# A change to a kernel

A Trainium2 kernel in raw Bass. Each change is traced through the code before it is run; then its result is given, and at the end why.

## The inputs

The reference program's inputs, by name, type and shape:

~~~text
x: float32 [8, 256, 128]
ctx_512: float32 [8, 64, 64]
L0_xattn_Wq: float32 [128, 128]
L0_xattn_bq: float32 [128]
L0_xattn_Wk: float32 [64, 128]
L0_xattn_bk: float32 [128]
L0_xattn_Wv: float32 [64, 128]
L0_xattn_bv: float32 [128]
L0_xattn_Wo: float32 [128, 128]
L0_xattn_bo: float32 [128]
L0_ffn_Wg: float32 [8, 128, 512]
L0_ffn_Wu: float32 [8, 128, 512]
L0_ffn_Wd: float32 [8, 512, 128]
~~~

## The kernel

This version passes the check below. Parts that the changes do not touch are left out, as marked.

~~~python
from contextlib import ExitStack
import concourse.bass as bass
from concourse import mybir
from concourse.alu_op_type import AluOpType as ALU
F32 = mybir.dt.float32
BF16 = mybir.dt.bfloat16
F16 = mybir.dt.float16
I32 = mybir.dt.int32
F32R = mybir.dt.float32r
ACT = mybir.ActivationFunctionType
AX = mybir.AxisListType
P = 128
# ... lines 13 to 15 left out
def build(nc, x, ctx_in, Wq, bq, Wk, bk, Wv, bv, Wo, bo, Wg, Wu, Wd, out):
    B, LQ, D = x.shape
    _, LK, DC = ctx_in.shape
    E, _, F = Wg.shape
    H = 16
    DH = D // H
    SCALE = float(DH) ** -0.5
    T = LQ // P
    NT = B * T
    R = 4
    J = H // R
    PAIRS = H // 2
    VC = 2 * DH + 2
    CB = 512 // LQ
    NC = B // CB
# ... lines 31 to 35 left out
    with ExitStack() as es:
# ... lines 37 to 44 left out
        wv_sb = sb("wv_sb", [DC + 1, D])
        wo_sb = sb("wo_sb", [P, D])
# ... lines 47 to 54 left out
        ident = sb("ident", [P, P])
        k_mask = sb("k_mask", [P, J])
        ones3 = sb("ones3", [3, P])
        half_c = sb("half_c", [P, 4])
        silu_c = sb("silu_c", [P, 4])
        bqs = sb("bqs", [P, 1])
        stats = sb("stats", [P, NT, 6])
        mv = sb("mv", [P, NT, 2])
        rstd = sb("rstd", [P, NT])
        vare = sb("vare", [P, NT])
        xn = sb("xn", [P, 8, D])
        xnT = [sb(f"xnT{i}", [P, CH]) for i in range(2)]
        xbo = x_sb
        x1 = x_sb
        xh = sb("xh", [P, NC, CH], F16)
        xl = sb("xl", [P, NC, CH], F16)
        ctxT = sb("ctxT", [DC + 1, B, 2, LK])
        q_hi = sb("q_hi", [P, B - CB, LQ], F32R)
        q_lo = sb("q_lo", [P, B - CB, LQ], F32R)
        q_all = w16[:, :, :, :].rearrange("p m e f -> p (m e f)").bitcast(F32R)[:, 0:R * (B - CB) * LQ].rearrange(
            "p (r b q) -> p r b q", r=R, b=B - CB)
        k_rows = sb("k_rows", [P, R, B, LK], F32R)
        v_res = sb("v_res", [P, B, PAIRS, DH])
        v_part = [sb(f"v_part{n}", [P, B, PAIRS, VC], BF16) for n in range(3)]
        q_op = sb("q_op", [P, 2, R, LQ], F32R)
        k_op = [sb(f"k_op{i}", [P, R, J * LK], F32R) for i in range(2)]
        nmax = [sb(f"nmax{i}", [P, 2, T, J]) for i in range(2)]
        nmax_parts = [sb(f"nmax_parts{i}", [P, 2, T, 32]) for i in range(2)]
        prob = [sb(f"prob{i}", [P, 4, LQ]) for i in range(2)]
        p_hi = [sb(f"p_hi{i}", [P, 4, LQ], F16) for i in range(2)]
        p_lo = [sb(f"p_lo{i}", [P, 4, LQ], F16) for i in range(2)]
        rsum = sb("rsum", [P, T, PAIRS, 2])
        o_sb = sb("o_sb", [P, T, H, DH])
        oT = sb("oT", [P, LQ])
        wmaxe = sb("wmaxe", [P, 3, E])
# ... lines 90 to 96 left out
        hh = [p_hi[i // 2][:, 2 * (i % 2):2 * (i % 2) + 2, :].rearrange("p r q -> p (r q)") for i in range(4)]
        hl = [p_lo[i // 2][:, 2 * (i % 2):2 * (i % 2) + 2, :].rearrange("p r q -> p (r q)") for i in range(4)]
        yT = v_res[:, :, :, :].rearrange("p b r d -> p (b r d)")
# ... lines 100 to 106 stand in the diff
        U = 2 * B
        s_x = [sem(f"x_loaded{c}") for c in range(NC)]
        s_bo, s_rep = sem("bo_loaded"), sem("weight_columns_repeated")
        s_wsc = sem("weights_scaled")
        s_wme = sem("expert_weight_max")
        s_qall = [sem(f"query_rows_loaded{c}") for c in range(1, NC)]
        s_ctx, s_wq, s_small = sem("ctx_loaded"), sem("wq_loaded"), sem("small_loaded")
        s_w = [sem(f"ffn_weights_loaded{n}") for n in range(E // 2)]
        s_ident, s_cst, s_pset, s_vset, s_mask = (sem("identity_set"), sem("constants_set"), sem("operands_cleared"), sem("ones_set"),
                                                  sem("mask_set"))
        s_bq_ps, s_bqr, s_wv, s_wo = sem("bq_in_psum"), sem("bq_loaded"), sem("wv_loaded"), sem("wo_loaded")
        s_ctxT_ps, s_ctxT, s_kT_ps, s_v_ps = sem("ctxT_in_psum"), sem("ctxT_copied"), sem("kT_in_psum"), sem("v_in_psum")
        s_kh, s_kl = sem("k_hi_ready"), sem("k_lo_ready")
# ... lines 120 to 124 left out
        s_qop = [[sem(f"q_operand_loaded{i}_{h}") for h in range(2)] for i in range(2)]
# ... lines 126 to 128 left out
        s_st_ps, s_p, s_ph, s_pl = sem("shifted_in_psum"), sem("prob_ready"), sem("prob_hi"), sem("prob_lo")
        s_o_ps, s_rs, s_o = sem("out_in_psum"), sem("sums_inverted"), sem("out_normed")
        s_oT_ps, s_oT, s_wo_ps, s_x1 = sem("oT_in_psum"), sem("oT_copied"), sem("wo_in_psum"), sem("x1_ready")
        s_wmax, s_wmT_ps, s_wm1, s_wd = sem("weight_max"), sem("weight_maxT_in_psum"), sem("weight_max_all"), sem("weight_max_diag")
        s_wb_ps, s_fac = sem("weight_max_in_psum"), sem("factors")
        s_wh, s_wl = sem("weights_hi"), sem("weights_lo")
        s_st2, s_mv2, s_ve2, s_rstd2, s_xn2 = sem("ln2_stats"), sem("ln2_mean_var"), sem("ln2_var_eps"), sem("ln2_rstd"), sem("ln2_rows")
# ... lines 136 to 208 left out
        def _(pool):
# ... lines 210 to 213 left out
            pool.memset(half_c[:, :], -0.5).then_inc(s_cst, 1)
# ... lines 215 to 220 left out
            def root(c):
                pool.wait_ge(s_ve, c + 1)
                pool.tensor_tensor(rstd[:, 4 * c:4 * c + 4], vare[:, 4 * c:4 * c + 4], half_c[:, :], ALU.pow).then_inc(s_rstd, 1)
            def add_bo(c):
                pool.wait_ge(s_xn, 4 * c + 4)
                pool.tensor_tensor(xbo[:, 4 * c:4 * c + 4, :], x_sb[:, 4 * c:4 * c + 4, :],
                                   bo_sb[:, :].unsqueeze(1).to_broadcast([P, 4, D]), ALU.add).then_inc(s_xbo, 1)
            for c in range(NC):
                root(c)
            pool.wait_ge(s_bo, 16)
            for c in range(NC):
                add_bo(c)
            def prob_low(u, h, reuse):
                pool.wait_ge(s_ph, u + 1)
                if reuse:
                    pool.wait_ge(s_o_ps, u - 1)
                pool.tensor_tensor(p_lo[h][:, :, :], prob[h][:, :, :], p_hi[h][:, :, :], ALU.subtract).then_inc(s_pl, 1)
            def key_operand(u, b, i, h):
                pool.wait_ge(s_st_ps, u - 3)
                pool.tensor_tensor(k_op[i][:, 2 * h:2 * h + 2, :].rearrange("p r (j k) -> p r j k", j=J),
                                   k_rows[:, 2 * h:2 * h + 2, bass.ds(b, 1), :].bitcast(F32).to_broadcast([P, 2, J, LK]),
                                   k_mask[:, :].unsqueeze(1).unsqueeze(3).to_broadcast([P, 2, J, LK]), ALU.mult).then_inc(s_kop, 1)
            for u in range(4):
                prob_low(u, u % 2, u >= 2)
            pool.wait_ge(s_kop, 8)
            with pool.Fori(1, U // 4 - 1) as n:
                for v in range(4):
                    prob_low(n * 4 + v, v % 2, True)
                    key_operand(n * 4 + (v + 4), n * 2 + (v // 2 + 2), v // 2, v % 2)
            prob_low(U - 4, 0, True)
            def root2(c):
                pool.wait_ge(s_ve2, c + 1)
                pool.tensor_tensor(rstd[:, 4 * c:4 * c + 4], vare[:, 4 * c:4 * c + 4], half_c[:, :], ALU.pow).then_inc(s_rstd2, 1)
            def weights_low(e):
                for m in range(3):
                    pool.wait_ge(s_wh, e * 3 + (m + 1))
                    pool.tensor_tensor(w16[:, 3 + m, bass.ds(e, 1), :], w32[:, m, bass.ds(e, 1), :], w16[:, m, bass.ds(e, 1), :],
                                       ALU.subtract).then_inc(s_wl, 1)
# ... lines 259 to 270 stand in the diff
            nc.scalar.activation(silu_c[:, :], half_c[:, :], ACT.Exp).then_inc(s_table, 1)
            act.wait_ge(s_ctxT_ps, 1)
            for m in range(2):
                nc.scalar.copy(ctxT[0:DC, :, m, :], ps[0:DC, 7, :].rearrange("p (b k) -> p b k", k=LK)).then_inc(s_ctxT, 1)
            act.wait_ge(s_wq, 16)
            nc.scalar.mul(w_op[:, :, :, :], wq_sb[:, :].rearrange("p (r a d) -> p r a d", r=R, a=1).to_broadcast([P, R, 3, 32]), SCALE).then_inc(s_bqs, 1)
            def key_high(r):
# ... lines 278 to 280 left out
                nc.scalar.copy(k_rows[0:3 * 32, r, :, :], ps[0:3 * 32, r, :].rearrange("p (b k) -> p b k", k=LK)).then_inc(s_kh, 1)
            def rows_T(c):
                act.wait_ge(s_xnT_ps, c + 1)
                nc.scalar.copy(xnT[c % 2][:, :], ps[:, XT_BANK[c], :]).then_inc(s_xnT, 1)
            def query_high(c):
                act.wait_ge(s_q_ps, R + c)
                nc.scalar.activation(q_hi[:, CB * (c - 1):CB * c, :], ps[:, Q_BANK[R + c - 1], :].rearrange("p (b q) -> p b q", q=LQ),
                                     ACT.Identity, bias=bqs[:, 0:1]).then_inc(s_qh, 1)
            def first_query_high(r):
                act.wait_ge(s_q_ps, r + 1)
                nc.scalar.activation(q_op[0:3 * 32, :, r, :], ps[0:3 * 32, Q_BANK[r], :].rearrange("p (b q) -> p b q", q=LQ),
# ... lines 292 to 294 left out
            nc.scalar.mul(bq_op[0:3 * 32, :], ps[0:3 * 32, 4, 0:R], SCALE).then_inc(s_bqs, 1)
            key_high(1)
            rows_T(0)
            nc.scalar.mul(bqs[:, :], bq_sb[:, :], SCALE).then_inc(s_bqs, 1)
            act.wait_ge(s_bqs, 2)
            nc.scalar.mul(wq_sb[:, :], wq_sb[:, :], SCALE).then_inc(s_bqs, 1)
            key_high(2)
            key_high(3)
            act.wait_ge(s_bqs, 4)
            for r in range(R):
                first_query_high(r)
            rows_T(1)
            act.wait_ge(s_v_ps, 1)
            act.wait_ge(s_pset, 4)
            for n in range(2):
                for j in range(2):
                    half = slice(LK * j, LK * j + LK)
                    nc.scalar.copy(v_part[0][half, 4 * n:4 * n + 4, :, DH * j:DH * j + DH].rearrange("p b r d -> p (b r) d"),
                                   ps[half, 2 + n, :].rearrange("p (r j d) -> p r j d", j=2, d=DH)[:, :, j, :]).then_inc(s_v1, 1)
            query_high(1)
            rows_T(2)
            query_high(2)
            act.wait_ge(s_vr, 4)
            for j in range(2):
                half = slice(LK * j, LK * j + LK)
                nc.scalar.copy(v_part[1][half, :, :, DH * j:DH * j + DH].rearrange("p b r d -> p (b r) d"),
                               v_res[half, :, :, :].rearrange("p b r d -> p (b r) d")).then_inc(s_v2, 1)
            def shift_rows(u, i, h):
                act.wait_ge(s_nmT_ps, u + 1)
                nc.scalar.copy(q_op[3 * 32:P, i, 2 * h:2 * h + 2, :],
                               ps[0:32, 2 * h, :].rearrange("p (r q) -> p r q", r=2)).then_inc(s_nmT, 1)
            shift_rows(0, 0, 0)
            rows_T(3)
            query_high(3)
            def exps(u, h, reuse):
                act.wait_ge(s_st_ps, u + 1)
                if reuse:
                    act.wait_ge(s_pl, u - 1)
                nc.scalar.activation(prob[h][:, :, :], ps[:, ST_BANK:ST_BANK + 2, :].rearrange("p r (t q) -> p (r t) q", t=2),
                                     ACT.Exp).then_inc(s_p, 1)
            def high_part(u, h, reuse):
                act.wait_ge(s_p, u + 1)
# ... lines 337 to 351 stand in the diff
                nc.scalar.activation(xh[:, c, :], ps[:, X2_BANK[c], :], ACT.Copy, scale=X_SCALE).then_inc(s_xh, 1)
            for u in range(4):
                slot(u, u // 2, u, u)
# ... lines 355 to 375 stand in the diff
            def high(i, u):
                act.wait_ge(s_h, i + 1)
                nc.scalar.copy(hh[u], h32[u]).then_inc(s_hh, 1)
            def body(e, fresh, split=False):
                for u in range(FT):
                    i = e * FT + u
# ... lines 382 to 387 stand in the diff
                        high(i - 1, (u - 1) % 4)
# ... lines 389 to 404 stand in the diff
        @block.vector
        def _(dve):
            nc.vector.memset(ctxT[DC:DC + 1, :, :, :], 1.0).then_inc(s_vset, 1)
            nc.vector.memset(ones3[:, :], 1.0).then_inc(s_vset, 1)
            dve.wait_ge(s_ident, 1)
            nc.vector.tensor_copy(ident_op[:, :, :, :], ident[:, :].rearrange("p (r a d) -> p r a d", r=R, a=1).to_broadcast([P, R, 3, 32])).then_inc(s_rep, 1)
            nc.vector.tensor_reduce(k_mask[0:3 * 32, :], ident[0:3 * 32, :].rearrange("p (a j d) -> p j a d", j=J, d=DH), AX.XY, ALU.add).then_inc(s_mask, 1)
            nc.vector.tensor_reduce(k_mask[3 * 32:P, :], ident[3 * 32:P, :].rearrange("p (n c) -> p c n", c=J), AX.X, ALU.add).then_inc(s_mask, 1)
            def norm_stats(c):
# ... lines 414 to 416 left out
                for t in range(4 * c, 4 * c + 4):
                    dve.wait_ge(s_st, t + 1)
                    nc.vector.bn_aggr(mv[:, t, :], stats[:, t, :]).then_inc(s_mv, 1)
                dve.wait_ge(s_mv, 4 * c + 4)
                nc.vector.tensor_scalar(vare[:, 4 * c:4 * c + 4], mv[:, 4 * c:4 * c + 4, 1], EPS, None, ALU.add).then_inc(s_ve, 1)
            def norm_rows(c):
# ... lines 423 to 425 left out
                for t in range(4 * c, 4 * c + 4):
                    nc.vector.tensor_scalar(xn[:, t % 8, :], x_sb[:, t, :], mv[:, t, 0:1], rstd[:, t:t + 1], ALU.subtract, ALU.mult).then_inc(s_xn, 1)
            def key_low(r):
                dve.wait_ge(s_kh, r + 1)
                nc.vector.tensor_tensor(k_rows[64:96, r, :, :], ps[64:96, r, :].rearrange("p (b k) -> p b k", k=LK),
                                        k_rows[64:96, r, :, :].bitcast(F32), ALU.subtract).then_inc(s_kl, 1)
# ... lines 432 to 436 left out
            def query_low(c):
                dve.wait_ge(s_qh, R + c)
                nc.vector.scalar_tensor_tensor(out=q_lo[:, CB * (c - 1):CB * c, :], in0=ps[:, Q_BANK[R + c - 1], :].rearrange("p (b q) -> p b q", q=LQ),
                                               scalar=bqs[:, 0:1], in1=q_hi[:, CB * (c - 1):CB * c, :].bitcast(F32),
                                               op0=ALU.add, op1=ALU.subtract).then_inc(s_ql, 1)
            def key_operand(u, b, i, h, reuse):
                if reuse:
                    dve.wait_ge(s_st_ps, u - 3)
                nc.vector.tensor_tensor(k_op[i][:, 2 * h:2 * h + 2, :].rearrange("p r (j k) -> p r j k", j=J),
                                        k_rows[:, 2 * h:2 * h + 2, bass.ds(b, 1), :].bitcast(F32).to_broadcast([P, 2, J, LK]),
                                        k_mask[:, :].unsqueeze(1).unsqueeze(3).to_broadcast([P, 2, J, LK]), ALU.mult).then_inc(s_kop, 1)
            def value_residue():
                dve.wait_ge(s_v1, 4)
                for n in range(2):
                    for j in range(2):
                        half = slice(LK * j, LK * j + LK)
                        nc.vector.tensor_tensor(v_res[half, 4 * n:4 * n + 4, :, :].rearrange("p b r d -> p (b r) d"),
                                                ps[half, 2 + n, :].rearrange("p (r j d) -> p r j d", j=2, d=DH)[:, :, j, :],
                                                v_part[0][half, 4 * n:4 * n + 4, :, DH * j:DH * j + DH].rearrange("p b r d -> p (b r) d"),
                                                ALU.subtract).then_inc(s_vr, 1)
            def value_last():
                dve.wait_ge(s_v2, 2)
                for j in range(2):
                    half = slice(LK * j, LK * j + LK)
                    nc.vector.tensor_tensor(v_part[2][half, :, :, DH * j:DH * j + DH].rearrange("p b r d -> p (b r) d"),
                                            v_res[half, :, :, :].rearrange("p b r d -> p (b r) d"),
                                            v_part[1][half, :, :, DH * j:DH * j + DH].rearrange("p b r d -> p (b r) d"),
                                            ALU.subtract).then_inc(s_v3, 1)
            def row_max(u, h):
                dve.wait_ge(s_s_ps, u + 1)
                nc.vector.tensor_reduce(nmax[h][:, :, :, :], ps[:, 2 * h:2 * h + 2, :].rearrange("p r (t j k) -> p (r t j) k", t=T, j=J),
                                        AX.X, ALU.max, negate=True).then_inc(s_nm, 1)
                dve.wait_ge(s_nm, u + 1)
                hi, lo = nmax_parts[h][:, :, :, 0:J], nmax_parts[h][:, :, :, J:2 * J]
# ... lines 471 to 488 stand in the diff
            def weights_low0():
                for m in range(3):
                    dve.wait_ge(s_wh, m + 1)
                    nc.vector.tensor_tensor(w16[:, 3 + m, 0, :], w32[:, m, 0, :], w16[:, m, 0, :], ALU.subtract).then_inc(s_wl, 1)
            def norm2(c):
                dve.wait_ge(s_x1, CB * (c + 1))
                for t in range(4):
                    nc.vector.bn_stats(stats[:, t, :], x1[:, c * 4 + t, :]).then_inc(s_st2, 1)
                dve.wait_ge(s_st2, c * 4 + 4)
                for t in range(4):
                    nc.vector.bn_aggr(mv[:, t, :], stats[:, t, :]).then_inc(s_mv2, 1)
                dve.wait_ge(s_mv2, c * 4 + 4)
                nc.vector.tensor_scalar(vare[:, 4 * c:4 * c + 4], mv[:, 0:4, 1], EPS, None, ALU.add).then_inc(s_ve2, 1)
                if c > 0:
                    dve.wait_ge(s_x2_ps, c)
            def norm2_rows(c):
                dve.wait_ge(s_rstd2, c + 1)
                for t in range(4):
                    nc.vector.tensor_scalar(xn[:, t, :], x1[:, c * 4 + t, :], mv[:, t, 0:1], rstd[:, c * 4 + t:c * 4 + t + 1],
                                            ALU.subtract, ALU.mult).then_inc(s_xn2, 1)
            def rows_low(c):
                dve.wait_ge(s_xh, c + 1)
                nc.vector.scalar_tensor_tensor(out=xl[:, c, :], in0=ps[:, X2_BANK[c], :], scalar=X_SCALE,
                                               in1=xh[:, c, :], op0=ALU.mult, op1=ALU.subtract).then_inc(s_xl, 1)
            def weights_max(e):
# ... lines 514 to 527 stand in the diff
            dve.wait_ge(s_pset, 4)
            for j in range(2):
# ... lines 530 to 539 left out
            dve.wait_ge(s_kl, R)
            key_operand(0, 0, 0, 0, False)
# ... lines 542 to 544 left out
            key_operand(1, 0, 0, 1, False)
# ... lines 546 to 549 left out
            row_max(0, 0)
# ... lines 551 to 553 left out
            row_max(1, 1)
            query_low(2)
            value_last()
            query_low(3)
            key_operand(2, 1, 1, 0, False)
            key_operand(3, 1, 1, 1, False)
            for n in range(E // 2):
# ... lines 561 to 581 stand in the diff
            dve.wait_ge(s_wm1, 1)
            nc.vector.tensor_scalar(wmaxd[:, 0:3], ident[0:3, 0:3], wmaxd[:, 3:4], None, ALU.mult).then_inc(s_wd, 1)
            dve.wait_ge(s_wb_ps, 1)
            nc.vector.tensor_scalar(wmax[:, :], ps[:, 0, LQ:LQ + 3], 1e-30, 1e30, ALU.max, ALU.min).then_inc(s_wm1, 1)
            dve.wait_ge(s_wm1, 2)
            nc.vector.tensor_scalar(wexp[:, :].bitcast(I32), wmax[:, :].bitcast(I32), 0x7F800000, None, ALU.bitwise_and).then_inc(s_wm1, 1)
            dve.wait_ge(s_wm1, 3)
            nc.vector.reciprocal(fac[:, 4:7], wexp[:, :]).then_inc(s_wm1, 1)
            dve.wait_ge(s_wm1, 4)
            nc.vector.tensor_scalar(wscale[:, :], fac[:, 4:7], W_TOP, None, ALU.mult).then_inc(s_wm1, 1)
            nc.vector.tensor_scalar(fac[:, 0:1], wexp[:, 0:1], 1.0 / (W_TOP * X_SCALE), None, ALU.mult).then_inc(s_wm1, 1)
            nc.vector.tensor_scalar(fac[:, 1:2], fac[:, 4:5], 0.5 / (W_TOP * X_SCALE), None, ALU.mult).then_inc(s_wm1, 1)
            nc.vector.tensor_scalar(fac[:, 3:4], wexp[:, 0:1], wexp[:, 1:2], 2.0 / W_TOP, ALU.mult, ALU.mult).then_inc(s_wm1, 1)
            dve.wait_ge(s_wm1, 8)
            nc.vector.tensor_scalar(fac[:, 2:3], fac[:, 3:4], wexp[:, 2:3], None, ALU.mult).then_inc(s_fac, 1)
# ... lines 597 to 607 stand in the diff
                nc.vector.scalar_tensor_tensor(out=h32[u], in0=ps[:, 2 + u % 2, :], scalar=fac[:, 1:2],
                                               in1=sg[u], op0=ALU.mult, op1=ALU.mult).then_inc(s_h, 1)
            def low(i, u):
                dve.wait_ge(s_hh, i + 1)
                nc.vector.tensor_tensor(hl[u], h32[u], hh[u], ALU.subtract).then_inc(s_hl, 1)
            def y_out(c):
                dve.wait_ge(s_d, (c + 1) * (E * FT))
                if c > 0:
                    dve.wait_ge(s_y_ps, c)
                nc.vector.tensor_scalar(yT, ps[:, 4, :], fac[:, 2:3], None, ALU.mult).then_inc(s_yT, 1)
            def y_add(c):
# ... lines 619 to 621 left out
                nc.vector.tensor_tensor(y_sb[c % 2].rearrange("p (t d) -> p t d", d=D), ps[:, 6, :].rearrange("p (t d) -> p t d", d=D),
                                        x1[:, 4 * c:4 * c + 4, :], ALU.add).then_inc(s_y, 1)
            def body(e, fresh=False, c=None, split=False):
                for u in range(FT):
# ... lines 626 to 654 stand in the diff
            y_add(NC - 1)
        @block.tensor
        def _(pe):
            pe.wait_ge(s_ident, 1)
            def warm(count):
                for _ in range(count):
                    nc.tensor.transpose(ps[:, 5, 0:P], ident[:, :], ident[:, :])
            warm(12)
            pe.wait_ge(s_ctx, 16)
            for n in range(KT_TILES):
                mm = nc.tensor.transpose(ps[0:DC, 7, P * n:P * n + P], ctx_sb[:, n, :], ident[:, :])
            mm.then_inc(s_ctxT_ps, 1)
            warm(7)
            def bias_rows():
                pe.wait_ge(s_bqr, 16)
                for r in range(R):
                    mm = nc.tensor.matmul(ps[0:3 * 32, 4, r:r + 1], ident_op[:, r, :, :].rearrange("p a d -> p (a d)"), bq_sb[:, :], start=True, stop=True)
                mm.then_inc(s_bq_ps, 1)
            def keys(r):
                nc.tensor.matmul(ps[0:3 * 32, r, :], wk_op[:, r, :, :].rearrange("p a d -> p (a d)"), ctxT[:, :, 0, :], start=True, stop=True).then_inc(s_kT_ps, 1)
            def rows_T(c):
                pe.wait_ge(s_xn, 4 * c + 4)
                for t in range(4):
                    mm = nc.tensor.transpose(ps[:, XT_BANK[c], P * t:P * t + P], xn[:, (4 * c + t) % 8, :], ident[:, :])
                mm.then_inc(s_xnT_ps, 1)
            def first_queries(r):
                nc.tensor.matmul(ps[0:3 * 32, Q_BANK[r], :], w_op[:, r, :, :].rearrange("p a d -> p (a d)"), xnT[0][:, :], start=True, stop=True).then_inc(s_q_ps, 1)
            def queries(c):
                pe.wait_ge(s_xnT, c + 1)
                nc.tensor.matmul(ps[:, Q_BANK[R + c - 1], :], wq_sb[:, :], xnT[c % 2][:, :], start=True, stop=True).then_inc(s_q_ps, 1)
            def scores(u, i, h, reuse):
                pe.wait_ge(s_kop, u + 1)
                if reuse:
                    pe.wait_ge(s_nmT, u - 1)
                for t in range(T):
                    for r in range(2):
                        mm = nc.tensor.matmul(ps[:, 2 * h + r, J * LK * t:J * LK * (t + 1)], q_op[0:3 * 32, i, 2 * h + r, P * t:P * t + P],
                                              k_op[i][0:3 * 32, 2 * h + r, :], start=True, stop=True)
                mm.then_inc(s_s_ps, 1)
            def maxima_T(u, h):
                pe.wait_ge(s_nml, u + 1)
                for r in range(2):
                    for t in range(T):
                        mm = nc.tensor.transpose(ps[0:32, 2 * h, LQ * r + P * t:LQ * r + P * t + P], nmax_parts[h][:, r, t, :], ident[:, :])
                mm.then_inc(s_nmT_ps, 1)
            def shifted(u, i, h, reuse):
                pe.wait_ge(s_nmT, u + 1)
                if reuse:
                    pe.wait_ge(s_p, u)
                for r in range(2):
                    for t in range(2):
# ... lines 706 to 734 stand in the diff
                for t in range(4):
                    mm = nc.tensor.transpose(ps[:, X2_BANK[c], P * t:P * t + P], xn[:, t, :], ident[:, :])
                mm.then_inc(s_x2_ps, 1)
            def slot(u, b, v, at, n):
                i, h = v // 2, v % 2
                if at + 2 < U:
                    if at >= 2:
                        pe.wait_ge(s_qop[1 - i][h], n * 32 + 32 * i)
                    scores(u + 2, 1 - i, h, True)
# ... lines 744 to 756 stand in the diff
            keys(0)
            bias_rows()
            keys(1)
            rows_T(0)
            keys(2)
            keys(3)
            pe.wait_ge(s_xnT, 1)
            pe.wait_ge(s_bqs, 2)
            for r in range(R):
                first_queries(r)
            pe.wait_ge(s_ql, 1)
            rows_T(1)
            pe.wait_ge(s_ql, 2)
            pe.wait_ge(s_bqs, 4)
            queries(1)
            scores(0, 0, 0, False)
            pe.wait_ge(s_kl, R)
            pe.wait_ge(s_wv, 32)
            for b in range(B):
                mm = nc.tensor.matmul(ps[:, 2 + b // 4, P * (b % 4):P * (b % 4) + P], ctxT[:, b, :, :].rearrange("p m k -> p (m k)"),
                                      wv_sb[:, :], start=True, stop=True)
            mm.then_inc(s_v_ps, 1)
            pe.wait_ge(s_ql, R)
            rows_T(2)
            queries(2)
            pe.wait_ge(s_vr, 4)
            scores(1, 0, 1, False)
            maxima_T(0, 0)
            rows_T(3)
            pe.wait_ge(s_ql, R + 1)
            queries(3)
            pe.wait_ge(s_ql, R + NC - 1)
            shifted(0, 0, 0, False)
            maxima_T(1, 1)
            pe.wait_ge(s_v3, 2)
            pe.wait_ge(s_wo, 16)
            for u in range(4):
                slot(u, u // 2, u, u, 0)
            with pe.Fori(1, U // 4 - 1) as n:
                for v in range(4):
                    slot(n * 4 + v, n * 2 + v // 2, v, 4 + v, n)
            slot(U - 4, B - 2, 0, U - 4, U // 4 - 1)
            slot(U - 3, B - 2, 1, U - 3, U // 4 - 1)
# ... lines 800 to 811 stand in the diff
                nc.tensor.matmul(dst, ws_hi, hi, start=start, stop=False)
                nc.tensor.matmul(dst, ws_hi, lo, start=False, stop=False)
                return nc.tensor.matmul(dst, ws_lo, hi, start=False, stop=stop)
            def gate_up(i, c, e, u, fresh, arriving):
                if arriving:
                    pe.wait_ge(s_wl, e * 3 + 1)
                if not fresh:
# ... lines 819 to 821 left out
                if arriving:
                    pe.wait_ge(s_wl, e * 3 + 2)
                if not fresh:
# ... lines 825 to 829 left out
            def body(c, e, first=False, arriving=False):
                fresh = c == 0 and first
# ... lines 832 to 837 stand in the diff
                    else:
                        if first and u == 2 and c > 0:
                            pe.wait_ge(s_yT, c)
                        if arriving and u == 2:
                            pe.wait_ge(s_wl, e * 3 + 3)
                        down(i - 2, e, u - 2, first and u == 2, False)
            def rows_back(c):
# ... lines 845 to 847 left out
                for t in range(4):
                    mm = nc.tensor.transpose(ps[:, 6, P * t:P * t + P], yT[:, P * t:P * t + P], ident[:, :])
                mm.then_inc(s_y_ps, 1)
            pe.wait_ge(s_xl, 1)
            for c in range(NC):
                if c > 0:
# ... lines 854 to 866 stand in the diff
            down(last - 1, E - 1, 3, False, True)
            rows_back(NC - 1)
# ... lines 869 to 884 left out
~~~

## The check

Each version is built for the chip and then run in the instruction-level simulator with its race detector on. The run must end, and the outputs must be finite and agree with the reference within bounds. A version can fail by a data race, a semaphore race, a deadlock, NaN or inf, wrong values, a read of memory that it has not written, or a refusal by the build. The simulator fills memory that was never written with NaN and refuses most reads of bytes that still belong to an earlier tile.

## Change 1, to the kernel above

~~~diff
--- before.py
+++ after.py
@@ -100,7 +100,8 @@
         y_sb = [sb("y_sb", [P, CH])[:, :], xn[:, 4:8, :].rearrange("p t d -> p (t d)")]
         ps = es.enter_context(nc.psum_tensor("ps", [P, 8, 512], F32))
         s_table = sem("table_loaded")
-        ST_BANK, O_BANK, OT_BANK = 4, 6, 7
+        E_MID = E // 2
+        ST_BANK, O_BANK = 4, 6
         XT_BANK = (6, 4, 6, 4)
         Q_BANK = (4, 5, 7, 6, 5, 7, 5)
         X2_BANK = (1, 5, 5, 5)
@@ -259,12 +260,20 @@
             root2(0)
             for u in range(U - 3, U):
                 prob_low(u, u % 2, True)
-            weights_low(1)
+            def rows2(c):
+                pool.wait_ge(s_rstd2, c + 1)
+                for t in range(4):
+                    pool.tensor_scalar(xn[:, t, :], x1[:, c * 4 + t, :], mv[:, t, 0:1], rstd[:, c * 4 + t:c * 4 + t + 1],
+                                       ALU.subtract, ALU.mult).then_inc(s_xn2, 1)
+            with pool.Fori(1, E_MID + 1) as e:
+                weights_low(e)
             root2(1)
-            with pool.Fori(2, E) as e:
+            rows2(1)
+            with pool.Fori(E_MID + 1, E) as e:
                 weights_low(e)
             for c in range(2, NC):
                 root2(c)
+                rows2(c)
         @block.scalar
         def _(act):
             act.wait_ge(s_cst, 2)
@@ -337,15 +346,15 @@
                 if reuse:
                     act.wait_ge(s_o_ps, u - 1)
                 nc.scalar.copy(p_hi[h][:, :, :], prob[h][:, :, :]).then_inc(s_ph, 1)
-            def out_T(b):
+            def out_T(b, i):
                 act.wait_ge(s_oT_ps, b + 1)
-                nc.scalar.copy(oT[:, :], ps[:, OT_BANK, 0:LQ]).then_inc(s_oT, 1)
+                nc.scalar.copy(oT[:, :], ps[:, O_BANK + i, 0:LQ]).then_inc(s_oT, 1)
             def slot(u, b, v, at):
                 exps(u, v % 2, at >= 2)
                 if at + 1 < U:
                     shift_rows(u + 1, (v + 1) // 2 % 2, (v + 1) % 2)
                 if v % 2 == 0 and at >= 4:
-                    out_T(b - 2)
+                    out_T(b - 2, v // 2)
                 high_part(u, v % 2, at >= 2)
             def rows_high(c):
                 act.wait_ge(s_x2_ps, c + 1)
@@ -355,21 +364,22 @@
             with act.Fori(1, U // 4 - 1) as n:
                 for v in range(4):
                     slot(n * 4 + v, n * 2 + v // 2, v, 4 + v)
-            slot(U - 4, B - 2, 0, U - 4)
-            slot(U - 3, B - 2, 1, U - 3)
-            slot(U - 2, B - 1, 2, U - 2)
-            rows_high(0)
-            slot(U - 1, B - 1, 3, U - 1)
-            act.wait_ge(s_table, 1)
-            nc.scalar.activation(silu_c[:, :], half_c[:, :], ACT.Silu).then_inc(s_table, 1)
-            out_T(B - 2)
             def weights(e):
                 for m in range(3):
                     weight_high(m, e)
             def weight_high(m, e):
                 act.wait_ge(s_wsc, e * 3 + (m + 1))
                 nc.scalar.copy(w16[:, m, bass.ds(e, 1), :], w32[:, m, bass.ds(e, 1), :]).then_inc(s_wh, 1)
+            slot(U - 4, B - 2, 0, U - 4)
+            slot(U - 3, B - 2, 1, U - 3)
+            slot(U - 2, B - 1, 2, U - 2)
+            rows_high(0)
+            exps(U - 1, 1, True)
+            act.wait_ge(s_fac, 1)
             weights(0)
+            high_part(U - 1, 1, True)
+            act.wait_ge(s_table, 1)
+            nc.scalar.activation(silu_c[:, :], half_c[:, :], ACT.Silu).then_inc(s_table, 1)
             def silu(i, u):
                 act.wait_ge(s_g, i + 1)
                 nc.scalar.activation(sg[u], ps[:, u % 2, :], ACT.Silu, scale=fac[:, 0:1]).then_inc(s_sg, 1)
@@ -382,6 +392,10 @@
                     if not fresh:
                         act.wait_ge(s_h, i - 3)
                     silu(i, u)
+                    if fresh and u == 0:
+                        out_T(B - 2, 0)
+                    if fresh and u == 3:
+                        act.wait_ge(s_o_ps, U)
                     if not (fresh and u == 0):
                         if not fresh:
                             act.wait_ge(s_d, i - 4)
@@ -389,16 +403,19 @@
                     if split and u < 3:
                         weight_high(u, e + 1)
             body(0, True, True)
-            out_T(B - 1)
+            out_T(B - 1, 1)
+            with act.Fori(1, E_MID + 1) as e:
+                body(e, False, True)
             rows_high(1)
-            with act.Fori(1, E - 1) as e:
+            with act.Fori(E_MID + 1, E - 1) as e:
                 body(e, False, True)
             body(E - 1, False)
             for c in range(1, NC):
-                body(E * c, False)
+                with act.Fori(E * c, E * c + E_MID + 1) as e:
+                    body(e, False)
                 if c + 1 < NC:
                     rows_high(c + 1)
-                with act.Fori(E * c + 1, E * c + E) as e:
+                with act.Fori(E * c + E_MID + 1, E * c + E) as e:
                     body(e, False)
             act.wait_ge(s_d, NC * E * FT - 4)
             high(NC * E * FT - 1, 3)
@@ -471,18 +488,18 @@
                 nc.vector.tensor_copy(hi.bitcast(F32R), nmax[h][:, :, :, :]).then_inc(s_nmh, 1)
                 dve.wait_ge(s_nmh, u + 1)
                 nc.vector.tensor_tensor(lo, nmax[h][:, :, :, :], hi, ALU.subtract).then_inc(s_nml, 1)
-            def norm_out(b):
+            def norm_out(b, i):
                 dve.wait_ge(s_o_ps, b * 2 + 2)
-                o_ps = ps[:, O_BANK, 0:T * PAIRS * VC].rearrange("p (t r c) -> p t r c", t=T, c=VC)
+                o_ps = ps[:, O_BANK + i, 0:T * PAIRS * VC].rearrange("p (t r c) -> p t r c", t=T, c=VC)
                 nc.vector.reciprocal(rsum[:, :, :, :], o_ps[:, :, :, 2 * DH:VC]).then_inc(s_rs, 1)
                 dve.wait_ge(s_rs, b + 1)
                 for t in range(T):
                     nc.vector.tensor_tensor(o_sb[:, t, :, :].rearrange("p (r j) d -> p r j d", j=2),
                                             o_ps[:, t, :, 0:2 * DH].rearrange("p r (j d) -> p r j d", j=2),
                                             rsum[:, t, :, :].unsqueeze(3).to_broadcast([P, PAIRS, 2, DH]), ALU.mult).then_inc(s_o, 1)
-            def residual(b):
+            def residual(b, i):
                 dve.wait_ge(s_wo_ps, b + 1)
-                nc.vector.tensor_tensor(x1[:, bass.ds(b * T, T), :], ps[:, OT_BANK, LQ:2 * LQ].rearrange("p (t d) -> p t d", t=T),
+                nc.vector.tensor_tensor(x1[:, bass.ds(b * T, T), :], ps[:, O_BANK + i, LQ:2 * LQ].rearrange("p (t d) -> p t d", t=T),
                                         xbo[:, bass.ds(b * T, T), :], ALU.add).then_inc(s_x1, 1)
             def weight_scale(m, e):
                 nc.vector.tensor_scalar(w32[:, m, bass.ds(e, 1), :], w32[:, m, bass.ds(e, 1), :], wscale[:, m:m + 1], None, ALU.mult).then_inc(s_wsc, 1)
@@ -514,14 +531,14 @@
                 nc.vector.tensor_reduce(wmaxe[:, :, bass.ds(e, 1)], w32[:, :, bass.ds(e, 1), :], AX.X, ALU.max,
                                         apply_absolute_value=True).then_inc(s_wme, 1)
             def slot(u, b, v, at):
-                if v % 2 == 1 and at >= 5:
-                    residual(b - 2)
                 if v % 2 == 1 and at >= 3:
-                    norm_out(b - 1)
+                    norm_out(b - 1, 1 - v // 2)
                 if at + 2 < U:
                     row_max(u + 2, v % 2)
                 if at < 4:
                     key_operand(u + 4, b + 2, v // 2, v % 2, True)
+                if v % 2 == 0 and at >= 4:
+                    residual(b - 2, v // 2)
             norm_stats(0)
             dve.wait_ge(s_small, 32)
             nc.vector.tensor_copy(wk_op[:, :, :, :], wk_sb[:, :].rearrange("p (r a d) -> p r a d", r=R, a=1).to_broadcast([DC + 1, R, 3, 32])).then_inc(s_rep, 1)
@@ -561,21 +578,20 @@
                 dve.wait_ge(s_w[n], 48)
             for u in range(4):
                 slot(u, u // 2, u, u)
-                if u % 2 == 1:
-                    weights_max(u // 2)
+                if u > 0:
+                    weights_max(u - 1)
             dve.wait_ge(s_xbo, NC)
             with dve.Fori(1, U // 4 - 1) as n:
                 for v in range(4):
                     slot(n * 4 + v, n * 2 + v // 2, v, 4 + v)
                     if v % 2 == 0:
-                        weights_max(n * 2 + v // 2)
+                        weights_max(n * 2 + (v // 2 + 1))
             slot(U - 4, B - 2, 0, U - 4)
-            norm2(0)
-            weights_max(E - 2)
+            weights_max(E - 1)
             slot(U - 3, B - 2, 1, U - 3)
-            weights_max(E - 1)
             dve.wait_ge(s_wme, E)
             nc.vector.tensor_reduce(wmax[:, :], wmaxe[:, :, :], AX.X, ALU.max).then_inc(s_wmax, 1)
+            norm2(0)
             norm2_rows(0)
             dve.wait_ge(s_wmT_ps, 1)
             nc.vector.tensor_reduce(wmaxd[:, 3:4], ps[0:3, 0, 0:P], AX.X, ALU.max).then_inc(s_wm1, 1)
@@ -597,11 +613,9 @@
             dve.wait_ge(s_fac, 1)
             for m in range(3):
                 weight_scale(m, 0)
-            slot(U - 1, B - 1, 3, U - 1)
             rows_low(0)
             weights_low0()
-            residual(B - 2)
-            norm_out(B - 1)
+            slot(U - 1, B - 1, 3, U - 1)
             def hidden(i, u):
                 dve.wait_ge(s_u, i + 1)
                 dve.wait_ge(s_sg, i + 1)
@@ -626,29 +640,42 @@
                     i = e * FT + u
                     if split and u < 3:
                         weight_scale(u, e + 1)
+                    if fresh and u == 2:
+                        dve.wait_ge(s_pl, U)
                     hidden(i, u)
                     if not (fresh and u == 0):
+                        if fresh and u == 3:
+                            dve.wait_ge(s_o_ps, U)
                         low(i - 1, (u - 1) % 4)
                     if c is not None:
                         if u == 1 and c > 0:
                             y_out(c - 1)
-                        if u == 1 and c + 1 < NC:
-                            norm2(c + 1)
-                        if u == 2 and c + 1 < NC:
-                            norm2_rows(c + 1)
+                        if fresh and u == 2:
+                            residual(B - 2, 0)
+                            norm_out(B - 1, 1)
                 if c is not None:
                     if c > 0:
                         y_add(c - 1)
-                    if c + 1 < NC:
-                        rows_low(c + 1)
             body(0, True, 0, True)
-            residual(B - 1)
-            with dve.Fori(1, E - 1) as e:
+            residual(B - 1, 1)
+            with dve.Fori(1, E_MID) as e:
+                body(e, split=True)
+            norm2(1)
+            body(E_MID, split=True)
+            rows_low(1)
+            with dve.Fori(E_MID + 1, E - 1) as e:
                 body(e, split=True)
             body(E - 1)
             for c in range(1, NC):
                 body(E * c, False, c)
-                with dve.Fori(E * c + 1, E * c + E) as e:
+                with dve.Fori(E * c + 1, E * c + E_MID) as e:
+                    body(e)
+                if c + 1 < NC:
+                    norm2(c + 1)
+                body(E * c + E_MID)
+                if c + 1 < NC:
+                    rows_low(c + 1)
+                with dve.Fori(E * c + E_MID + 1, E * c + E) as e:
                     body(e)
             low(NC * E * FT - 1, 3)
             y_out(NC - 1)
@@ -706,29 +733,29 @@
                         mm = nc.tensor.matmul(ps[:, ST_BANK + r, LQ * t:LQ * t + LQ], k_op[i][:, 2 * h + r, P * t:P * t + P],
                                               q_op[:, i, 2 * h + r, :], start=True, stop=True)
                 mm.then_inc(s_st_ps, 1)
-            def values(u, b, h, reuse):
+            def values(u, b, i, h, reuse):
                 pe.wait_ge(s_ph, u + 1)
                 pe.wait_ge(s_pl, u + 1)
                 if reuse and h == 0:
-                    pe.wait_ge(s_o, b * T)
+                    pe.wait_ge(s_x1, b - 1)
                 for t in range(T):
                     for r in range(4):
                         c0 = (t * PAIRS + 4 * h + r) * VC
                         terms = [(p_hi, 0), (p_hi, 1), (p_hi, 2), (p_lo, 0), (p_lo, 1), (p_lo, 2)]
                         for k, (part, n) in enumerate(terms):
-                            mm = nc.tensor.matmul(ps[:, O_BANK, c0:c0 + VC], part[h][:, r, P * t:P * t + P],
+                            mm = nc.tensor.matmul(ps[:, O_BANK + i, c0:c0 + VC], part[h][:, r, P * t:P * t + P],
                                                   v_part[n][:, bass.ds(b, 1), 4 * h + r, :].rearrange("p a c -> p (a c)"),
                                                   start=(k == 0), stop=(k == len(terms) - 1))
                 mm.then_inc(s_o_ps, 1)
-            def out_T(b):
+            def out_T(b, i):
                 pe.wait_ge(s_o, b * T + T)
                 for t in range(T):
-                    mm = nc.tensor.transpose(ps[:, OT_BANK, P * t:P * t + P], o_sb[:, t, :, :].rearrange("p h d -> p (h d)"), ident[:, :])
+                    mm = nc.tensor.transpose(ps[:, O_BANK + i, P * t:P * t + P], o_sb[:, t, :, :].rearrange("p h d -> p (h d)"), ident[:, :])
                 mm.then_inc(s_oT_ps, 1)
-            def project(b):
+            def project(b, i):
                 pe.wait_ge(s_oT, b + 1)
                 for t in range(T):
-                    mm = nc.tensor.matmul(ps[:, OT_BANK, LQ + D * t:LQ + D * t + D], oT[:, P * t:P * t + P], wo_sb[:, :], start=True, stop=True)
+                    mm = nc.tensor.matmul(ps[:, O_BANK + i, LQ + D * t:LQ + D * t + D], oT[:, P * t:P * t + P], wo_sb[:, :], start=True, stop=True)
                 mm.then_inc(s_wo_ps, 1)
             def rows2_T(c):
                 pe.wait_ge(s_xn2, c * 4 + 4)
@@ -744,13 +771,13 @@
                 if at + 1 < U:
                     shifted(u + 1, (v + 1) // 2 % 2, (v + 1) % 2, True)
                 if h == 0 and at >= 4:
-                    project(b - 2)
+                    project(b - 2, v // 2)
                 if at >= 1:
-                    values(u - 1, b - 1 + h, 1 - h, h == 1 and at >= 3)
+                    values(u - 1, b - 1 + h, (v - 1) // 2 % 2, 1 - h, at >= 5)
                 if at + 2 < U:
                     maxima_T(u + 2, h)
-                if h == 1 and at >= 3:
-                    out_T(b - 1)
+                if h == 1 and 3 <= at < U - 1:
+                    out_T(b - 1, 1 - v // 2)
             pe.wait_ge(s_ctxT, 2)
             pe.wait_ge(s_vset, 1)
             pe.wait_ge(s_rep, 2)
@@ -800,12 +827,10 @@
             pe.wait_ge(s_wmax, 1)
             nc.tensor.transpose(ps[0:3, 0, 0:P], wmax[:, :], ident[:, :]).then_inc(s_wmT_ps, 1)
             rows2_T(0)
-            slot(U - 2, B - 1, 2, U - 2, U // 4 - 1)
             pe.wait_ge(s_wd, 1)
             nc.tensor.matmul(ps[:, 0, LQ:LQ + 3], ones3[0:3, :], wmaxd[0:3, 0:3], start=True, stop=True).then_inc(s_wb_ps, 1)
+            slot(U - 2, B - 1, 2, U - 2, U // 4 - 1)
             slot(U - 1, B - 1, 3, U - 1, U // 4 - 1)
-            project(B - 2)
-            values(U - 1, B - 1, 1, False)
             def three(dst, m, e, cols, hi, lo, start, stop):
                 ws_hi = w16[:, m, bass.ds(e, 1), cols].rearrange("p a c -> p (a c)")
                 ws_lo = w16[:, 3 + m, bass.ds(e, 1), cols].rearrange("p a c -> p (a c)")
@@ -832,6 +857,11 @@
                 for u in range(FT):
                     i = (c * E + e) * FT + u
                     gate_up(i, c, e, u, fresh and u < 2, arriving and u == 0)
+                    if fresh and u == 0:
+                        out_T(B - 2, 0)
+                    if fresh and u == 1:
+                        project(B - 2, 0)
+                        values(U - 1, B - 1, 1, 1, False)
                     if u < 2:
                         if not fresh:
                             down(i - 2, (E - 1) if first else e - 1, u + 2, False, first and u == 1)
@@ -854,13 +884,15 @@
                     pe.wait_ge(s_xl, c + 1)
                 body(c, 0, first=True, arriving=(c == 0))
                 if c == 0:
-                    out_T(B - 1)
-                    project(B - 1)
+                    out_T(B - 1, 1)
+                    project(B - 1, 1)
                 if c > 0:
                     rows_back(c - 1)
+                with pe.Fori(1, E_MID + 1) as e:
+                    body(c, e, arriving=(c == 0))
                 if c + 1 < NC:
                     rows2_T(c + 1)
-                with pe.Fori(1, E) as e:
+                with pe.Fori(E_MID + 1, E) as e:
                     body(c, e, arriving=(c == 0))
             last = NC * E * FT
             down(last - 2, E - 1, 2, False, False)
~~~

### Trace

1. Hunks in order.
 - Setup: `OT_BANK` goes, `E_MID = E // 2` arrives; `O_BANK` 6 is now indexed `O_BANK + i` (banks 6 and 7).
 - Pool: new `rows2(c)` writes `xn`, increments `s_xn2`; the weight-low loops split at `E_MID`.
 - ACT: `out_T(b, i)` reads bank `O_BANK + i`; the tail reorders `exps(U - 1)`, a wait on `s_fac`, `weights(0)`, `high_part(U - 1)`; `out_T(B - 2, 0)` moves into the first `body`; the `E_MID` splits.
 - DVE: `norm_out(b, i)`, `residual(b, i)`; in `slot`, `residual` moves from odd slots with `at >= 5` to even slots with `at >= 4`; `weights_max` is rescheduled; `norm2(0)` moves after the maximum reduce; `slot(U - 1)` moves after `weights_low0()`; the last residuals go into the first `body`; `norm2`/`rows_low` go to `E_MID`.
 - PE: `values` takes bank `i` and waits on `s_x1` instead of `s_o`; `out_T`, `project` take `i`; `out_T` is skipped at `U - 1`; the tail moves into `body`.

2. Sizes. `v_part` is filled in two groups of four batches and value matmuls use banks `2 + b // 4`, so B = 8 and U = 16. The ST bank holds two r × (t q) blocks in 512 columns, so LQ = 256, T = 2, CB = 2, NC = 4. wk/wq reshapes and `P` columns give D = 128, DH = 8, VC = 18, and T*PAIRS*VC = 288.

3. Shared bank: does `out_T` (columns 0:256) or `project` (256:512) overwrite live output (0:288)? `out_T(b)` waits `s_o >= b*T + T`, which is after both normalising instructions. `project(b)` waits `s_oT >= b + 1`, after ACT read columns 0:256. Residual waits `s_wo_ps >= b + 1`. The chain within one bank is complete, and the groups inside `values` run one after another, so their `start=True` clears do not cut an open group.

4. Bank parity. In PE `slot`, even slot v=0: `(v - 1)//2 % 2` = 1, batch b-1 odd; v=2: 0, batch b-1 even; v=1: 0 for even b; v=3: 1 for odd b. `out_T(b - 1, 1 - v // 2)`, `project(b - 2, v // 2)` and DVE's `norm_out(b - 1, 1 - v // 2)`, `residual(b - 2, v // 2)` follow the same parity. Bank 7's earlier users are the query rows; `pe.wait_ge(s_ql, R + NC - 1)` stands before the slots, so first use is clean.

5. Buffers `o_sb` and `oT`. `norm_out(b)` in DVE slot 2b+3 waits `s_o_ps >= 2b + 2`, raised by `values` in PE slot 2b+2; `out_T(b - 1)` stands in PE slot 2b+1. The Trainium skill's TensorE page says matmuls start and complete in program order, so `o_sb` has been read. For the last pair, `residual(B - 2, 0)` waits for `project(B - 2)`, itself after `out_T(B - 2)`, so `norm_out(B - 1, 1)` is ordered too.

6. The replaced wait: who supplies `s_x1` for `values`? The line is `pe.wait_ge(s_x1, b - 1)` when `reuse and h == 0`.
 - First use, at=5: the slot has b=2, argument b-1+h = 2, wait `s_x1 >= 1`. DVE slot 4 runs `residual(0, 0)`. Met.
 - Middle, at=9: b=4, wait 3. DVE even slots 4, 6, 8 gave residual(0), (1), (2). Met.
 - at=13: b=6, wait 5. Even slots 4, 6, 8, 10, 12 gave residual(0) to (4). Met, since `slot(U - 4, B - 2, 0, U - 4)` is called on DVE.
 - at=15: b=7, v=3, so `values(14, 7, 1, 0, True)` waits `s_x1 >= 6`. That needs residual(5), which the new condition `v % 2 == 0 and at >= 4` places in DVE slot 14.

7. Is slot 14 ever called on DVE? The old DVE tail is fully visible: hunk lines 561 to 581 hold `slot(U - 4 ...)` and `slot(U - 3 ...)`; lines 582 to 596 are the weight factor instructions; 597 to 607 hold `slot(U - 1 ...)`. Old slot 14 would have been empty there: v=2 skipped both `v % 2 == 1` branches, `at + 2 < U` is 16 < 16 false, and `at < 4` false. So the passing code omitted the call harmlessly. The new tail shows `slot(U - 3, B - 2, 1, U - 3)`, `norm2(0)`, `norm2_rows(0)`, the factors, `weight_scale(m, 0)`, `rows_low(0)`, `weights_low0()`, `slot(U - 1, B - 1, 3, U - 1)`. No `slot(U - 2, ...)` is added.

8. Could residual(5) come otherwise? DVE slot 15 has v=3, so its only action is `norm_out(6, 0)`. The remaining calls are `residual(B - 2, 0)` (batch 6) and `residual(B - 1, 1)` (batch 7). Old slot 15 did run `residual(b - 2)` = residual(5); moving the call to even slots dropped it. Total increments on `s_x1` by then: five.

9. Can batch 6's residual lift the count to 6 by accident? It sits in the first `body`, after `hidden` at u=2, which waits `s_u` and so needs PE `gate_up`, and it waits `s_wo_ps >= 7`, from `project(B - 2, 0)`. Both stand on PE after slot 15. PE is blocked inside slot 15 at `values`, so neither happens. DVE waits on PE and PE on DVE.

10. Does everything get that far? PE reaches `wait_ge(s_wmax, 1)` after slot 13; DVE passes slot 13 (`s_o_ps >= 12`, from PE slot 12) and reduces, as `weights_max` covers 0–2, 3–6, then `E - 1`, eight in all. `norm2(0)` waits `s_x1 >= 2`, met. Pool runs `prob_low(U - 4)` before `root2(0)`, so PE slot 13 is not blocked. `rows2_T(0)`, `s_wd`, the broadcast matmul and slot 14 follow; slot 14's `project(5, 1)` waits ACT's `out_T(5, 1)`, whose transpose was issued in PE slot 13. ACT's `s_fac` wait is supplied by DVE without slot 15. So PE does arrive at slot 15.

11. Bank 0 at the tail: the transpose of `wmax` overwrites maxima columns; `shifted(14)` in slot 13 waited `s_nmT >= 15`, so ACT had read them. That is clean.

12. Remaining changes, briefly. Pool's `rows2` operands are all in SBUF, so no PSUM rule is touched. `xn` columns and `mv` for c=1 would lie behind `s_rstd2` and `s_ve2`. These lie after the stall and cannot come first. The guards `s_o_ps, U` (`hh`/`p_hi`, `hl`/`p_lo`) and `s_pl, U` (`h32`/`prob`) likewise.

13. Weighing: no unordered access appears in the slot loop. The certain fault is the missing residual for batch B-3: PE waits for `s_x1 >= 6` with only five increments reachable, on every schedule. The forecast is a hang at PE slot U-1, with DVE, ACT and Pool then stopping behind it.

Verdict before the run: it deadlocks (chance of passing: 3 in 100).

### Result

The version deadlocked.

~~~text
DeadlockException: Deadlock detected!
simulate(): machine quiescent with 50 timeline(s) still parked — deadlock:
  core 0 I-1586: parked on SemWait { wait: SyncWait { sync_type: semaphore, id: 189, ant_name: Some("up_in_psum"), wait_mode: sem_ge_imm, wait_value: Some(1), wait_reg: None }, receive_overhead_ns: 11 }
  core 0 I-186: parked on SemWait { wait: SyncWait { sync_type: semaphore, id: 197, ant_name: Some("y_ready"), wait_mode: sem_ge_imm, wait_value: Some(1), wait_reg: None }, receive_overhead_ns: 0 }
  core 0 I-3228: parked on SemWait { wait: SyncWait { sync_type: semaphore, id: 171, ant_name: Some("x1_ready"), wait_mode: sem_ge_imm, wait_value: Some(6), wait_reg: None }, receive_overhead_ns: 29 }
~~~

## Trying a fix

Steps 7 to 9 found this fault. I-3228 is PE's `values(U - 1 - 1)` wait in slot 15: `x1_ready` must reach 6, and only five residuals ran. I-186, on `y_ready`, and I-1586, DVE's `hidden(0, 0)` on `up_in_psum`, stop behind it. The repair must supply batch `B - 3`.

~~~diff
--- before.py
+++ after.py
@@ -616,4 +616,5 @@
             rows_low(0)
             weights_low0()
+            slot(U - 2, B - 1, 2, U - 2)
             slot(U - 1, B - 1, 3, U - 1)
             def hidden(i, u):
~~~

The added DVE slot runs only `residual(5, 1)`, the sixth increment of `s_x1`. Its wait, `s_wo_ps >= 6`, is met by `project(5, 1)` in PE slot 14, which needs `s_wd` but no later DVE work; ahead of the `s_wd` producer the call would deadlock. It reads bank 7 before `values(14)` overwrites it. The main risk is a race in the rearranged feed-forward part or in left-out lines, which the stall hid. Chance of passing: 87 in 100.

The patched version passed the check.

The run confirms that the missing residual caused the deadlock: with the sixth increment, the simulator ends with correct values and reports no race. The patched version was not run on a chip. The patch cures the fault and keeps the change whole. Its place puts `residual(5, 1)` behind `weight_scale`, `rows_low(0)` and `weights_low0()`, so PE's `values` in slot U-1 cannot overlap those. The code would also allow the call straight after `dve.wait_ge(s_wb_ps, 1)`; no run tried that.

## Why change 1 failed

The deciding rule is the code's count: a wait for at least 6 needs six increments that do not depend on work behind the wait.

Before change 1 the wait in `values` was `s_o`, supplied by `norm_out`, and the odd-slot rule issued residual(5) in DVE's slot U-1. The uncalled slot U-2 had nothing to do on DVE.

A chip would hang as well: the Trainium skill's hang page names unsatisfiable semaphore waits as a cause.

The trace in hindsight. The forecast was right. Steps 6 and 7 decided it: the wait needs 6, and DVE never calls slot U-2. Step 8's five increments and step 9's closed loop hold.

Three steps have slips that do not bear on the verdict. Step 1 puts the last residuals in the first `body`: only `residual(B - 2, 0)` goes there, and `residual(B - 1, 1)` still follows it. Step 4 names only the query rows as earlier users of bank 7: the context transposes into `ps[0:DC, 7, ...]` use it too, and `pe.wait_ge(s_ctxT, 2)` orders them, so its conclusion stands. Step 2 speaks of one ST bank with both `r` blocks in 512 columns: `ps[:, ST_BANK:ST_BANK + 2, :]` spans two banks, one for each `r`, and each holds the two `t` blocks of `LQ` columns, so LQ = 256 stands. The slot, bank and wait numbers recount correctly; step 2's sizes are inferred from printed loops and shapes, and the count of 6 agrees with B = 8.

The first result confirms step 10, that PE gets as far as slot U-1. It did not test step 12, whose `rows2` and `hh` accesses lie after the stall. The patched version ran them in the simulator, and no second fault showed.

To carry over. When work in a software-pipelined loop moves from one slot to another, list the tail slots that each engine calls outside the loop, and recount the semaphore for every wait that the moved work feeds, the last slot included.
